# Layer 0 right-neighbour tap as one block-diagonal matmul, with rescheduled image loads and stores and split inverse-transform evacuation

A Trainium2 kernel in raw Bass, reviewed for correctness before it was run.

## The reference

~~~python
import numpy as np
import jax
import jax.numpy as jnp
def _softmax(x, axis=-1):
    return jax.nn.softmax(x, axis=axis)
def _gelu(x):
    return jax.nn.gelu(x, approximate=True)
def _silu(x):
    return jax.nn.silu(x)
def _sigmoid(x):
    return jax.nn.sigmoid(x)
def _layernorm(x, axis=-1, eps=1e-5):
    m = jnp.mean(x, axis=axis, keepdims=True)
    v = jnp.var(x, axis=axis, keepdims=True)
    return (x - m) / jnp.sqrt(v + eps)
def _scatter_add(tgt, idx, src, axis=0):
    return tgt.at[idx].add(src)
def _segment_sum(src, seg, n):
    return jax.ops.segment_sum(src, seg, n)
kernel_name = 'mk_conv_preact_d2_conv_nchw32_c6f2e0'
def setup_inputs(seed: int = 0):
    np.random.seed(seed)
    _w = jnp.asarray
    def _rec_inputs():
        import jax
        import jax.numpy as jnp
        _gk = jax.random.key(seed)
        x = -0.000125 + 0.9999 * jax.random.normal(jax.random.fold_in(_gk, 1), (16, 32, 256, 256), jnp.float32)
        return x
    x = _rec_inputs()
    def _L0_conv_setup():
        import jax, jax.numpy as jnp
        import numpy as np
        B, C_IN, C_OUT, H, W = (16, 32, 32, 256, 256)
        M1, M2 = (32, 32)
        def _combi_forward(x, conv_w, conv_b, w1r, w1i, w2r, w2i):
            zrow = jnp.zeros_like(x[:, :, :1, :])
            zcol = jnp.zeros_like(x[:, :, :, :1])
            dh = jnp.concatenate([x[:, :, 1:, :] - x[:, :, :-1, :], zrow], axis=2)
            dw = jnp.concatenate([x[:, :, :, 1:] - x[:, :, :, :-1], zcol], axis=3)
            feats = jnp.concatenate([x, dh, dw], axis=1)
            diff_out = jnp.einsum('bchw,oc->bohw', feats, conv_w) + conv_b[None, :, None, None]
            xf = jnp.fft.rfft2(x, axes=(-2, -1))
            w1 = w1r + 1j * w1i
            w2 = w2r + 1j * w2i
            top = jnp.einsum('bixy,ioxy->boxy', xf[:, :, :M1, :M2], w1)
            bot = jnp.einsum('bixy,ioxy->boxy', xf[:, :, -M1:, :M2], w2)
            out_ft = jnp.zeros((B, C_OUT, H, W // 2 + 1), dtype=xf.dtype)
            out_ft = out_ft.at[:, :, :M1, :M2].set(top)
            out_ft = out_ft.at[:, :, -M1:, :M2].set(bot)
            fno_out = jnp.fft.irfft2(out_ft, s=(H, W), axes=(-2, -1))
            return diff_out + fno_out
        key = jax.random.key(seed)
        ks = jax.random.split(key, 7)
        scale = 1.0 / (C_IN * C_OUT)
        return {'x': jax.random.normal(ks[0], (B, C_IN, H, W), dtype=jnp.float32), 'conv_w': jax.random.normal(ks[1], (C_OUT, 3 * C_IN), dtype=jnp.float32) * (1.0 / np.sqrt(3 * C_IN)), 'conv_b': jax.random.normal(ks[2], (C_OUT,), dtype=jnp.float32) * 0.01, 'w1r': jax.random.normal(ks[3], (C_IN, C_OUT, M1, M2), dtype=jnp.float32) * scale, 'w1i': jax.random.normal(ks[4], (C_IN, C_OUT, M1, M2), dtype=jnp.float32) * scale, 'w2r': jax.random.normal(ks[5], (C_IN, C_OUT, M1, M2), dtype=jnp.float32) * scale, 'w2i': jax.random.normal(ks[6], (C_IN, C_OUT, M1, M2), dtype=jnp.float32) * scale}
    _L0_conv_all = _L0_conv_setup()
    _L0_conv_in = {k: v for k, v in _L0_conv_all.items() if k in ('conv_w', 'conv_b', 'w1r', 'w1i', 'w2r', 'w2i', )}
    del _L0_conv_all
    def _L1_conv_setup():
        import jax, jax.numpy as jnp
        import numpy as np
        STRIDE = (1, 1)
        PADDING = (1, 1)
        key = jax.random.key(seed)
        k1, k2, k3 = jax.random.split(key, 3)
        x = jax.random.normal(k1, (8, 32, 512, 512), dtype=jnp.float32)
        weight = jax.random.uniform(k2, (32, 32, 3, 3), dtype=jnp.float32)
        bias = jax.random.uniform(k3, (32,), dtype=jnp.float32)
        return {'x': x, 'weight': weight, 'bias': bias}
    _L1_conv_all = _L1_conv_setup()
    _L1_conv_in = {k: v for k, v in _L1_conv_all.items() if k in ('weight', 'bias', )}
    del _L1_conv_all
    return {
        "x": x,
        "L0_conv_conv_w": _L0_conv_in["conv_w"],
        "L0_conv_conv_b": _L0_conv_in["conv_b"],
        "L0_conv_w1r": _L0_conv_in["w1r"],
        "L0_conv_w1i": _L0_conv_in["w1i"],
        "L0_conv_w2r": _L0_conv_in["w2r"],
        "L0_conv_w2i": _L0_conv_in["w2i"],
        "L1_conv_weight": _L1_conv_in["weight"],
        "L1_conv_bias": _L1_conv_in["bias"],
    }
def reference(x, L0_conv_conv_w, L0_conv_conv_b, L0_conv_w1r, L0_conv_w1i, L0_conv_w2r, L0_conv_w2i, L1_conv_weight, L1_conv_bias):
    import jax
    import jax.numpy as jnp
    def _L0_conv_ref(x, conv_w, conv_b, w1r, w1i, w2r, w2i):
        import jax, jax.numpy as jnp
        import numpy as np
        B, C_IN, C_OUT, H, W = (16, 32, 32, 256, 256)
        M1, M2 = (32, 32)
        def _combi_forward(x, conv_w, conv_b, w1r, w1i, w2r, w2i):
            zrow = jnp.zeros_like(x[:, :, :1, :])
            zcol = jnp.zeros_like(x[:, :, :, :1])
            dh = jnp.concatenate([x[:, :, 1:, :] - x[:, :, :-1, :], zrow], axis=2)
            dw = jnp.concatenate([x[:, :, :, 1:] - x[:, :, :, :-1], zcol], axis=3)
            feats = jnp.concatenate([x, dh, dw], axis=1)
            diff_out = jnp.einsum('bchw,oc->bohw', feats, conv_w) + conv_b[None, :, None, None]
            xf = jnp.fft.rfft2(x, axes=(-2, -1))
            w1 = w1r + 1j * w1i
            w2 = w2r + 1j * w2i
            top = jnp.einsum('bixy,ioxy->boxy', xf[:, :, :M1, :M2], w1)
            bot = jnp.einsum('bixy,ioxy->boxy', xf[:, :, -M1:, :M2], w2)
            out_ft = jnp.zeros((B, C_OUT, H, W // 2 + 1), dtype=xf.dtype)
            out_ft = out_ft.at[:, :, :M1, :M2].set(top)
            out_ft = out_ft.at[:, :, -M1:, :M2].set(bot)
            fno_out = jnp.fft.irfft2(out_ft, s=(H, W), axes=(-2, -1))
            return diff_out + fno_out
        return _combi_forward(x, conv_w, conv_b, w1r, w1i, w2r, w2i)
    def _L1_conv_ref(x, weight, bias):
        import jax, jax.numpy as jnp
        import numpy as np
        STRIDE = (1, 1)
        PADDING = (1, 1)
        out = jax.lax.conv_general_dilated(x, weight, window_strides=STRIDE, padding=[(PADDING[0], PADDING[0]), (PADDING[1], PADDING[1])], dimension_numbers=('NCHW', 'OIHW', 'NCHW'))
        out = out + bias[None, :, None, None]
        return out
    def _gn(v, G=16, eps=1e-5):
        B_, C_, H_, W_ = v.shape
        g = v.reshape(B_, G, C_ // G, H_, W_)
        m = jnp.mean(g, axis=(2, 3, 4), keepdims=True)
        s = jnp.var(g, axis=(2, 3, 4), keepdims=True)
        return ((g - m) / jnp.sqrt(s + eps)).reshape(v.shape)
    def _ln_c(v, eps=1e-6):
        m = jnp.mean(v, axis=1, keepdims=True)
        s = jnp.var(v, axis=1, keepdims=True)
        return (v - m) / jnp.sqrt(s + eps)
    def _ln_t(v, eps=1e-5):
        m = jnp.mean(v, axis=-1, keepdims=True)
        s = jnp.var(v, axis=-1, keepdims=True)
        return (v - m) / jnp.sqrt(s + eps)
    def _to_tokens(v):
        B_, C_, H_, W_ = v.shape
        return v.reshape(B_, C_, H_ * W_).transpose(0, 2, 1)
    def _from_tokens(t, like):
        B_, C_, H_, W_ = like.shape
        return t.transpose(0, 2, 1).reshape(B_, C_, H_, W_)
    x = x + _L0_conv_ref(_gn(x), L0_conv_conv_w, L0_conv_conv_b, L0_conv_w1r, L0_conv_w1i, L0_conv_w2r, L0_conv_w2i)
    x = x + _L1_conv_ref(_gn(x), L1_conv_weight, L1_conv_bias)
    return x
_drawn_inputs = setup_inputs
def setup_inputs(seed=0):
    import zlib
    import numpy as np
    out = dict(_drawn_inputs(seed))
    spreads = {}
    factors = {'L0_conv_conv_b': 8.0,
     'L0_conv_w1r': 33.582,
     'L0_conv_w1i': 33.396,
     'L0_conv_w2r': 33.763,
     'L0_conv_w2i': 33.734}
    for name, (base, spread) in spreads.items():
        noise = np.random.default_rng([zlib.crc32(name.encode()), seed]).standard_normal(out[name].shape)
        drawn = base * np.exp(spread * noise) if base else spread * noise
        out[name] = jnp.asarray(drawn.astype(out[name].dtype))
    for name, factor in factors.items():
        out[name] = (out[name] * factor).astype(out[name].dtype)
    return out
~~~

## The kernel before

This version passed the check below.

Parts that the change does not touch are left out, as marked.

~~~python
from contextlib import ExitStack
import numpy as np
import concourse.bass as bass
from concourse import mybir
F32 = mybir.dt.float32
F16 = mybir.dt.float16
ALU = mybir.AluOpType
ACT = mybir.ActivationFunctionType
AX_X = mybir.AxisListType.X
B, C, H, W = 16, 32, 256, 256
M1, M2 = 32, 32
P = 128
EPS = 1e-5
CC = 4
NQ = C // CC
NG = CC // 2
NK = M1 + 1
KS = 4
KP = -(-NK // KS) * KS
KQ = KP // KS
YK = NK + KP
AHEAD = 4
NHI = 4
CA = 3
ND = 4 * KS
TQ = 4
NT = M1 // TQ
MJ = 4
MM = M2 // MJ
J = 4
GC = 4
NC = H // (J * GC)
RING = 4
GR = RING * GC
WP = W + 4
X0 = 2
NP = 3
NQD = NC // RING
IP = 4
PER = NC + IP + NC
SH = 128.0
SF = 4096.0
SY = 8.0
SW = 16384.0
def tables():
# ... lines 46 to 69 left out
    return {"t_fwd_h": np.ascontiguousarray(th), "t_fwd_w": np.ascontiguousarray(tw),
            "t_inv_h": inv_h.astype(np.float32), "t_inv_w": iw.astype(np.float32),
            "t_mats": mats.astype(np.float32)}
def wait(eng, sem, count):
    if not (isinstance(count, int) and count <= 0):
        eng.wait_ge(sem, count)
def program(nc, x, cw, cb, w1r, w1i, w2r, w2i, w3, b3, t_fwd_h, t_fwd_w, t_inv_h, t_inv_w, t_mats, out):
    stat_d = nc.dram_tensor("stat_scratch", [B, 2, C], F32).ap()
    modes_d = nc.dram_tensor("modes_scratch", [MJ, 2, B, 2, M1, MM * C], F32).ap()
    with ExitStack() as ctx:
        gmax = ctx.enter_context(nc.sbuf_tensor("gmax", [P, 1], F32))
        mats = ctx.enter_context(nc.sbuf_tensor("mats", [P, 3, P], F32))
        with ExitStack() as both:
            modes = both.enter_context(nc.sbuf_tensor("modes", [P, B, KS, M1 // KS, M2], F32))
# ... lines 84 to 86 left out
def spectra(nc, x, t_fwd_h, t_fwd_w, t_mats, mats, modes, stat_d):
    N = B * NQ
    with ExitStack() as ctx:
        def sb(name, shape, dt):
            return ctx.enter_context(nc.sbuf_tensor(f"sp_{name}", shape, dt))
        def sem(name):
            return ctx.enter_context(nc.semaphore(f"sp_{name}"))
# ... lines 94 to 113 left out
        ps_y = [ctx.enter_context(nc.psum_tensor(f"ps_y{i}", [P, 512], F32)) for i in range(4)]
        ps_x = ctx.enter_context(nc.psum_tensor("ps_x", [P, 3, 512], F32))
        ps_s = ctx.enter_context(nc.psum_tensor("ps_s", [P, 2, 256], F32))
# ... lines 117 to 139 left out
        def _(sp):
            sp.dma_start(th[:], t_fwd_h).then_inc(tables_in, 16)
            sp.dma_start(tw[:], t_fwd_w).then_inc(tables_in, 16)
            sp.dma_start(mats[:], t_mats).then_inc(tables_in, 16)
            def load(b, q):
                sp.dma_start(xt[q][:].rearrange("p c a w -> p (c a) w"),
                             x[b, CC * q:CC * (q + 1)].rearrange("c (a p) w -> p (c a) w", a=2)).then_inc(x_in[q], 16)
# ... lines 147 to 254 left out
        LINKS = 7
# ... lines 256 to 354 left out
        def _(pe):
            pe.wait_ge(tables_in, 48)
            pe.wait_ge(ready, 3)
            def mean(b, q, i):
                pe.wait_ge(stats_in, 2 * (NQ * b + q) + i + 1)
                nc.tensor.matmul(ps_s[:, i, 0:NG], mats[:, 1, :], (mv[:, :, 0], vv[:])[i],
                                 start=True, stop=True).then_inc(stats_out, 1)
            def along_h(b, q, wh):
                n = NQ * b + q
# ... lines 364 to 408 left out
def mixing(nc, w1r, w1i, w2r, w2i, modes, modes_d, gmax):
    with ExitStack() as ctx:
        def sb(name, shape, dt):
            return ctx.enter_context(nc.sbuf_tensor(f"mx_{name}", shape, dt))
        def sem(name):
            return ctx.enter_context(nc.semaphore(f"mx_{name}"))
# ... lines 415 to 418 left out
        ps = [[ctx.enter_context(nc.psum_tensor(f"ps_m{i}{t}", [P, 512], F32)) for t in range(2)] for i in range(4)]
# ... lines 420 to 426 left out
        STORES = 16 * 2
# ... lines 428 to 437 left out
        def _(sp):
            def load(k, slot):
                for part, src, t0 in ((0, w1r, TQ * k), (1, w1i, TQ * k),
                                      (2, w2r, M1 - TQ - TQ * k), (3, w2i, M1 - TQ - TQ * k)):
                    sp.dma_start(w[slot][32 * part:32 * part + 32], src[:, :, bass.ds(t0, TQ), :]).then_inc(w_in[slot], 16)
            def store(k, slot):
                sp.wait_ge(g_out, TQ * k + TQ)
                for s in range(2):
# ... lines 446 to 489 left out
        def _(dve):
            def largest(k, slot):
                dve.wait_ge(g_out, TQ * k + TQ)
                dve.wait_ge(max_own, 2 * k + 1)
                nc.vector.tensor_reduce(top[:], g[slot][:].rearrange("p s t k -> p (s t k)"), AX_X, ALU.max,
                                        apply_absolute_value=True).then_inc(max_own, 1)
                dve.wait_ge(max_own, 2 * k + 2)
                nc.vector.tensor_tensor(gmax[:], gmax[:], top[:], ALU.max).then_inc(max_own, 1)
            def body(h, slot):
                k = 2 * h + slot
# ... lines 500 to 505 left out
                if not (isinstance(k, int) and k == 0):
                    largest(k - 1, 1 - slot)
            nc.vector.memset(gmax[:], 0.0).then_inc(max_own, 1)
            each_step(dve, body)
            largest(NT - 1, 1)
            dve.wait_ge(max_own, 2 * NT + 1)
        @block.tensor
        def _(pe):
            def body(h, slot):
                pe.wait_ge(w_in[slot], 64 * h + 64)
                for t in range(TQ):
# ... lines 517 to 520 left out
                    nc.tensor.matmul(ps[t][0][0:32, 511:512], xx[t % 2][:, 0].rearrange("p r b -> p (r b)"),
                                     xx[t % 2][:, 0, 0, 0:1], start=True, stop=True)
                    for m in range(MM):
                        for s in range(2):
                            rows = slice(64 * s, 64 * s + 64)
                            for j in range(MJ):
                                ky = MM * j + m
                                last = nc.tensor.matmul(
                                    ps[t][s][32 * j:32 * j + 32, C * m:C * (m + 1)],
                                    xx[t % 2][rows, ky].rearrange("p r b -> p (r b)"),
                                    w[slot][rows, :, TQ - 1 - t if s else t, ky], start=True, stop=True)
                    last.then_inc(mixed, 1)
            each_step(pe, body)
def images(nc, x, cw, cb, w3, b3, t_inv_h, t_inv_w, mats, gmax, stat_d, modes_d, out):
    with ExitStack() as ctx:
        def sb(name, shape, dt):
            return ctx.enter_context(nc.sbuf_tensor(f"im_{name}", shape, dt))
        def sem(name):
            return ctx.enter_context(nc.semaphore(f"im_{name}"))
        win = [sb(f"win{a}", [P, 2, GR, WP], F16) for a in range(2)]
        mid = [sb(f"mid{a}", [P, 2, GR, WP], F16) for a in range(2)]
        x1 = sb("x1", [P, H // J, W], F32)
        hn = [sb(f"hn{i}", [P, GC, W + 1], F32) for i in range(2)]
        gi = sb("gi", [P, H, C], F16)
        gm = sb("gm", [P, M2, C], F32)
        ih = sb("ih", [P, 2, H], F32)
        iw = sb("iw", [P, 2, W], F16)
        lw0 = sb("lw0", [P, 2, 2, 2, C], F16)
        lw1 = sb("lw1", [P, 2, 2, 3, C], F16)
        bs = sb("bs", [P, 2 * NC, 6], F32)
        sc0 = sb("sc0", [P, B, 2], F32)
        scc = sb("scc", [P, 2], F32)
        sc1 = sb("sc1", [P, 2], F32)
        mv = sb("mv", [P, 2], F32)
        mc = sb("mc", [P, 1], F32)
        pad = sb("pad", [P, 1], F32)
        dm = sb("dm", [P, 1], F32)
# ... lines 558 to 566 left out
        ps = ctx.enter_context(nc.psum_tensor("ps", [P, 2 * NP, 512], F32))
        ps_s = ctx.enter_context(nc.psum_tensor("ps_s3", [P, 512], F32))
# ... lines 569 to 575 left out
                             rows(x, b, kq, j)[r]).then_inc(x_in[j], 16)
        def load_modes(sp, b):
            for r in range(2):
                sp.dma_start(gm[64 * r:64 * r + 64].rearrange("p (j m) o -> p j (m o)", j=MJ),
                             modes_d[:, r, b].rearrange("j s k n -> (s k) j n")).then_inc(gm_in, 16)
        def first_loads(sp):
            load_modes(sp, 0)
            for j in range(2):
                start_load(sp, 0, 0, j)
        setup(nc, cw, cb, w3, b3, t_inv_h, t_inv_w, mats, gmax, stat_d, win, mid, ih, iw, lw0, lw1,
              sc0, eps, b3p, dc, q, ps_s, first_loads)
        h_out = sem("hn_out")
        hi_out = sem("win_hi")
        lo_out = sem("win_lo")
        mid_in = [[sem(f"mid_in{a}{i}") for i in range(RING)] for a in range(2)]
        below = [sem("below0"), sem("below1")]
        above = sem("above1")
        conv = [sem("conv0"), sem("conv1")]
        inv_ps = sem("inv_ps")
        inv_hi = sem("inv_hi")
        inv_lo = sem("inv_lo")
        bn_out = sem("bn_out")
        x1_out = sem("x1_out")
# ... lines 599 to 608 left out
        def copies(a, slot):
            g0 = GC * slot
            r = [(mid[a][64:128, :, g0:g0 + GC, :], win[a][0:64, :, g0:g0 + GC, :])]
            if slot < RING - 1:
                r.append((mid[a][0:64, :, g0 + 1:g0 + GC + 1, :], win[a][64:128, :, g0:g0 + GC, :]))
# ... lines 614 to 628 left out
        def _(sp):
            def step_over():
                sp.sem_inc(stepped, 1)
            def load(b, kq, j):
                wait(sp, x_in[j], 16 * J * (NQD * b + kq))
                step_over()
                wait(sp, o_st[j], 16 * J * (NQD * (b - 1) + kq + 1))
                start_load(sp, b, kq, j)
            def store(b, kq, j):
                sp.wait_ge(o_out, NC * b + RING * kq + 2 * j + 2)
                step_over()
                for r in range(J):
                    sp.dma_start(rows(out, b, kq, j)[r],
                                 x1[32 * r:32 * r + 32, bass.ds(4 * GC * kq + 2 * GC * j, 2 * GC), :]
                                 ).then_inc(o_st[j], 16)
            def shift(a, b, kq, slot):
                if not (isinstance(kq, int) and kq == 0 and slot < 3):
                    sp.wait_ge(conv[a], 2 * NC * b + 2 * (RING * kq + slot - RING + 1) + 1)
                    step_over()
                sp.wait_ge(lo_out, 2 * NC * b + NC * a + RING * kq + slot + 1)
                for dst, src in copies(a, slot):
                    sp.dma_start(dst, src).then_inc(mid_in[a][slot], 16)
            def body(b, last=False):
                shift(0, b, 0, 3)
                if not last:
                    wait(sp, inv_ps, IP * (b + 1))
                    load_modes(sp, b + 1)
                for j in range(2):
                    load(b, NQD - 1, j)
                with sp.Fori(1, NQD) as kq:
                    for slot in range(RING):
                        shift(0, b, kq, slot)
                sp.wait_ge(conv[0], 2 * NC * b + 2 * (NC - RING + 1))
                for r0 in (64, 96):
                    sp.dma_start(mid[0][r0:r0 + 32, :, 0:1, :], win[0][96:128, :, GR - 1:GR, :]).then_inc(below[0], 16)
                wait(sp, conv[1], 2 * NC * b)
                sp.dma_start(mid[1][0:64, :, 0:1, :], zeros[0:64]).then_inc(above, 16)
                for slot in range(RING):
                    shift(1, b, 0, slot)
                for slot in range(RING):
                    shift(1, b, 1, slot)
                    if slot % 2:
                        store(b, 0, slot // 2)
                with sp.Fori(2, NQD) as kq:
                    for slot in range(RING):
                        shift(1, b, kq, slot)
                        if slot % 2:
                            if not last:
                                load(b + 1, kq - 2, slot // 2)
                            store(b, kq - 1, slot // 2)
                sp.dma_start(mid[1][64:128, :, 0:1, :], zeros[64:128]).then_inc(below[1], 16)
                if not last:
                    shift(0, b + 1, 0, 0)
                    shift(0, b + 1, 0, 1)
                    load(b + 1, NQD - 2, 0)
                store(b, NQD - 1, 0)
                if not last:
                    shift(0, b + 1, 0, 2)
                    load(b + 1, NQD - 2, 1)
                store(b, NQD - 1, 1)
            sp.wait_ge(zeroed, 1)
            for slot in range(3):
                shift(0, 0, 0, slot)
            for kq in range(1, NQD - 1):
                for j in range(2):
                    load(0, kq, j)
            peeled(sp, body)
            for i in range(2):
                sp.wait_ge(o_st[i], 16 * J * B * NQD)
        @block.gpsimd
        def _(pool):
            nc.gpsimd.memset(zeros[:], 0.0).then_inc(zeroed, 1)
            def body(b, last=False):
                for n in range(2 * NC):
                    a, k = divmod(n, NC)
                    g0 = GC * k % GR
                    pool.wait_ge(hi_out, 2 * NC * b + n + 1)
                    nc.gpsimd.tensor_tensor(win[a][:, 1, g0:g0 + GC, X0:X0 + W + 1 - a], hn[n % 2][:, :, 0:W + 1 - a],
                                            win[a][:, 0, g0:g0 + GC, X0:X0 + W + 1 - a], ALU.subtract
                                            ).then_inc(lo_out, 1)
            peeled(pool, body)
        @block.scalar
        def _(act):
            def produce(a, b, k):
                n = 2 * NC * b + NC * a + k
                g0 = GC * k % GR
                wait(act, lo_out, n - 1)
                wait(act, conv[a], 2 * NC * b + max(0, 2 * (k - RING + 1)))
                wd = W + 1 - a
                if a == 0:
                    act.wait_ge(x_in[k // 2 % 2], 16 * J * (NQD * b + k // RING + 1))
                    s, t = scc[:, 0:1], scc[:, 1:2]
                    nc.scalar.activation(hn[k % 2][:, :, 0:W], x1[:, GC * k:GC * (k + 1)], ACT.Identity, bias=t, scale=s).then_inc(h_out, 1)
                    nc.scalar.activation(hn[k % 2][:, :, W:W + 1], x1[:, GC * k:GC * (k + 1), W - 1:W], ACT.Identity,
                                         bias=t, scale=s).then_inc(h_out, 1)
                    act.wait_ge(h_out, 3 * NC * b + 2 * k + 2)
                else:
                    nc.scalar.activation(hn[k % 2][:, :, 0:W], x1[:, GC * k:GC * (k + 1)], ACT.Identity,
                                         bias=sc1[:, 1:2], scale=sc1[:, 0:1]).then_inc(h_out, 1)
                    act.wait_ge(h_out, 3 * NC * b + 2 * NC + k + 1)
                nc.scalar.copy(win[a][:, 0, g0:g0 + GC, X0:X0 + wd], hn[k % 2][:, :, 0:wd]).then_inc(hi_out, 1)
            def invert(b, i, slot):
                act.wait_ge(inv_ps, IP * b + i + 1)
                for h in range(2):
                    last = nc.scalar.copy(
                        gi[0:64, :, 8 * i + h:8 * i + 8:2].rearrange("p h o -> p o h"),
                        ps[64 * h:64 * h + 64, 2 * slot:2 * slot + 2].rearrange("p a (c h) -> p (a c) h", c=2))
                last.then_inc(inv_hi, 1)
            def body(b, last=False):
                nc.scalar.copy(scc[:], sc0[:, b:b + 1, :] if isinstance(b, int) else sc0[:, bass.ds(b, 1), :]).then_inc(scc_out, 1)
                act.wait_ge(scc_out, b + 1)
                for k in range(NC):
                    produce(0, b, k)
                if not last:
                    invert(b + 1, 0, (IP + NC) % NP)
                act.wait_ge(mean_out, 2 * b + 2)
                nc.scalar.activation(sd[:], ps_s[:, 1:2], ACT.Sqrt, bias=eps[:, 0:1], scale=SH ** -2).then_inc(std_out, 1)
                act.wait_ge(norm_out, b + 1)
                for k in range(NC):
                    produce(1, b, k)
                    if not last and 1 <= k < IP:
                        invert(b + 1, k, (IP + NC + k) % NP)
            for i in range(IP):
                invert(0, i, i % NP)
            peeled(act, body)
        LINKS = 9
        @block.vector
        def _(dve):
            def invert(b, i, slot):
                dve.wait_ge(inv_hi, IP * b + i + 1)
                for h in range(2):
                    last = nc.vector.tensor_tensor(
                        gi[64:128, :, 8 * i + h:8 * i + 8:2].rearrange("p h o -> p o h"),
                        ps[64 * h:64 * h + 64, 2 * slot:2 * slot + 2].rearrange("p a (c h) -> p (a c) h", c=2),
                        gi[0:64, :, 8 * i + h:8 * i + 8:2].rearrange("p h o -> p o h"), ALU.subtract)
                last.then_inc(inv_lo, 1)
            def constant_mode(b):
                dve.wait_ge(gm_in, 32 * b + 32)
                nc.vector.tensor_tensor(gm[0:1, 0, :], gm[0:1, 0, :], dc[:], ALU.add).then_inc(gm_dc, 1)
            def evacuate(a, b, k):
                i = IP + (NC + IP) * a + k
                slot = i % NP
                dve.wait_ge(conv[a], 2 * NC * b + 2 * k + 2)
                banks = ps[:, 2 * slot:2 * slot + 2, :].rearrange("p a w -> p (a w)")
                if a == 0:
                    nc.vector.scalar_tensor_tensor(
# ... lines 775 to 777 left out
                    for h in range(2):
                        last = nc.vector.bn_stats(bs[:, 2 * k + h, :],
                                                  x1[:, GC * k + 2 * h:GC * k + 2 * h + 2].rearrange("p g w -> p (g w)"))
                    last.then_inc(bn_out, 1)
                else:
                    nc.vector.scalar_tensor_tensor(
                        out=x1[:, GC * k:GC * (k + 1)].rearrange("p g w -> p (g w)"), in0=banks, scalar=q[:, 1:2],
                        in1=x1[:, GC * k:GC * (k + 1)].rearrange("p g w -> p (g w)"), op0=ALU.mult, op1=ALU.add
                        ).then_inc(o_out, 1)
            def statistics(b):
                m = LINKS * b
                dve.wait_ge(bn_out, NC * b + NC)
                nc.vector.tensor_copy(pad[:], bs[:, 0, 0:1])
                nc.vector.bn_aggr(mv[:], bs[:].rearrange("p n s -> p (n s)")).then_inc(own, 1)
                dve.wait_ge(own, m + 1)
                nc.vector.tensor_tensor(mc[:], mv[:, 0:1], b3p[:], ALU.subtract).then_inc(mean_in, 1)
                dve.wait_ge(mean_in, 2 * b + 1)
                dve.wait_ge(mean_out, 2 * b + 1)
                nc.vector.tensor_tensor(dm[:], mc[:], ps_s[:, 0:1], ALU.subtract).then_inc(own, 1)
                dve.wait_ge(own, m + 2)
                nc.vector.scalar_tensor_tensor(out=vv[:], in0=dm[:], scalar=dm[:, 0:1], in1=mv[:, 1:2],
                                               op0=ALU.mult, op1=ALU.add).then_inc(mean_in, 1)
                dve.wait_ge(std_out, b + 1)
                nc.vector.tensor_scalar(hv[:], ps_s[:, 1:2], 0.5 / SH ** 2, 0.5 * EPS / SH ** 2, ALU.mult, ALU.add
                                        ).then_inc(own, 1)
                nc.vector.reciprocal(rs[:], sd[:]).then_inc(own, 1)
                nc.vector.tensor_tensor(ns[:], b3p[:], ps_s[:, 0:1], ALU.add).then_inc(own, 1)
                dve.wait_ge(own, m + 5)
                nc.vector.tensor_scalar(dm[:], ns[:], -1.0, None, ALU.mult).then_inc(own, 1)
                nc.vector.tensor_tensor(hv[:], hv[:], rs[:], ALU.mult).then_inc(own, 1)
                dve.wait_ge(own, m + 7)
                nc.vector.scalar_tensor_tensor(out=rs[:], in0=sd[:], scalar=0.5, in1=hv[:], op0=ALU.mult, op1=ALU.add
                                               ).then_inc(own, 1)
                dve.wait_ge(own, m + 8)
                nc.vector.reciprocal(sc1[:, 0:1], rs[:]).then_inc(own, 1)
                dve.wait_ge(own, m + 9)
                nc.vector.tensor_tensor(sc1[:, 1:2], dm[:], sc1[:, 0:1], ALU.mult).then_inc(norm_out, 1)
            def body(b, last=False):
                for k in range(NC):
                    evacuate(0, b, k)
                    if k == 0 and not last:
                        constant_mode(b + 1)
                statistics(b)
                if not last:
                    for i in range(IP):
                        invert(b + 1, i, (IP + NC + i) % NP)
                for k in range(NC):
                    evacuate(1, b, k)
            constant_mode(0)
            for i in range(IP):
                invert(0, i, i % NP)
            peeled(dve, body)
        @block.tensor
        def _(pe):
            def moving(a, buf, hl, g, dx):
                g %= GR
                c = slice(X0 + dx, X0 + dx + W)
                if g + 2 <= GR:
                    return [(0, 2, buf[a][:, hl, g:g + 2, c])]
                return [(0, 1, buf[a][:, hl, g:g + 1, c]), (1, 1, buf[a][:, hl, 0:1, c])]
            def chunk_ready(a, b, k):
                if k < NC:
                    pe.wait_ge(mid_in[a][k % RING], mid_count(a, b, k // RING, k % RING))
                else:
                    pe.wait_ge(below[a], (32 if a == 0 else 16) * (b + 1))
                if a == 1 and k == 0:
                    pe.wait_ge(above, 16 * (b + 1))
            def layer0(b, p):
                k = p // 2
                bank = bank_of(IP + k) + p % 2
                if p % 2 == 0:
                    chunk_ready(0, b, k)
                    if k >= NP:
                        pe.wait_ge(x1_out, NC * b + k - NP + 1)
                    elif isinstance(b, int) and b == 0:
                        pe.wait_ge(inv_lo, IP - NP + k + 1)
                    else:
                        pe.wait_ge(o_out, NC * b + k - NP + 1)
                else:
                    chunk_ready(0, b, k + 1)
                if p == 0:
                    pe.wait_ge(inv_lo, IP * (b + 1))
                g = 2 * p
                for dx in range(2):
                    for wl, xl in ((0, 0), (1, 0), (0, 1)):
                        for half, buf, gg in ((0, win, g), (1, mid, g + 1)):
                            for at, count, rhs in moving(0, buf, xl, gg, dx):
                                nc.tensor.matmul(ps[64 * half:64 * half + 64, bank, W * at:W * (at + count)],
                                                 lw0[:, wl, dx].rearrange("p m o -> p (m o)"), rhs,
                                                 start=(dx == wl == xl == at == 0), stop=False, skip_group_check=True)
                for i in range(2):
                    for hl in range(2):
                        r = J * (g + i)
                        last = nc.tensor.matmul(ps[:, bank, W * i:W * (i + 1)],
                                                gi[:, r:r + J, :].rearrange("p h o -> p (h o)"), iw[:, hl, :],
                                                start=False, stop=(i == hl == 1), skip_group_check=True)
                last.then_inc(conv[0], 1)
            def layer1(b, p, last_image):
                k = p // 2
                bank = bank_of(2 * IP + NC + k) + p % 2
                if p % 2 == 0:
                    chunk_ready(1, b, k)
                    if k >= NP:
                        pe.wait_ge(o_out, NC * b + k - NP + 1)
                    elif last_image:
                        pe.wait_ge(x1_out, NC * b + NC)
                    else:
                        pe.wait_ge(inv_lo, IP * (b + 1) + IP - NP + k + 1)
                else:
                    chunk_ready(1, b, k + 1)
                g = 2 * p
                for dx in range(3):
                    for wl, xl in ((0, 0), (1, 0), (0, 1)):
                        for j, variant, buf, gg in ((0, 0, mid, g), (1, 1, win, g), (2, 0, win, g), (3, 1, mid, g + 1)):
                            for at, count, rhs in moving(1, buf, xl, gg, dx - 1):
                                last = nc.tensor.matmul(ps[32 * j:32 * j + 32, bank, W * at:W * (at + count)],
                                                        lw1[:, wl, variant, dx, :], rhs,
# ... lines 895 to 897 left out
            def bank_of(i):
                return 2 * (i % NP)
            def invert(b, i, bank):
                if i == 0:
                    pe.wait_ge(gm_dc, b + 1)
                if i >= NP:
                    pe.wait_ge(inv_lo, IP * b + i - NP + 1)
                elif not (isinstance(b, int) and b == 0):
                    pe.wait_ge(x1_out, NC * b - NP + i + 1)
                for bk in range(2):
                    for c in range(2):
                        for t in range(4):
                            o = 8 * i + 4 * bk + 2 * c + t // 2
                            last = nc.tensor.matmul(
                                ps[32 * t:32 * t + 32, bank + bk, H * c:H * (c + 1)],
                                gm[:, :, o], ih[:, t % 2, :], start=(c == 0), stop=(c == 1), skip_group_check=True)
                last.then_inc(inv_ps, 1)
            def body(b, last=False):
                for p in range(2 * NC):
                    layer0(b, p)
                def inverts(which):
                    for i in () if last else which:
                        invert(b + 1, i, bank_of(IP + NC + i))
                inverts((0, 1))
                for i in range(2):
                    pe.wait_ge(mean_in, 2 * b + i + 1)
                    nc.tensor.matmul(ps_s[:, i:i + 1], mats[:, 0, :], (mc, vv)[i][:], start=True, stop=True
                                     ).then_inc(mean_out, 1)
                inverts((2, 3))
                for p in range(2 * NC):
                    layer1(b, p, last)
            for i in range(IP):
                invert(0, i, bank_of(i))
            peeled(pe, body)
def setup(nc, cw, cb, w3, b3, t_inv_h, t_inv_w, mats, gmax, stat_d, win, mid, ih, iw, lw0, lw1,
          sc0, eps, b3p, dc, q, ps_s, first_loads):
    with ExitStack() as ctx:
        def sb(name, shape, dt):
            return ctx.enter_context(nc.sbuf_tensor(f"su_{name}", shape, dt))
        def sem(name):
            return ctx.enter_context(nc.semaphore(f"su_{name}"))
        c0 = sb("c0", [P, 3, C], F32)
        c1 = sb("c1", [P, C, 9], F32)
        t0 = sb("t0", [P, 3, C], F32)
        z = sb("z", [P, 3 * C], F32)
        h0 = sb("h0", [P, 2, 3, C], F16)
        h1 = sb("h1", [P, 2, 9, C], F16)
        fw = sb("fw", [P, W], F32)
        mx = sb("mx", [P, 3], F32)
# ... lines 947 to 951 left out
        LOADS = 16 * (6 * J + 4)
# ... lines 953 to 959 left out
        def _(sp):
            n = 0
            with nc.allow_non_contiguous_dma("weights are gathered once"):
                for j in range(J):
                    s = slice(32 * j, 32 * j + 32)
                    for t in range(3):
                        sp.dma_start(c0[s, t, :], cw[:, C * t:C * (t + 1)].rearrange("o c -> c o")).then_inc(loaded, 16)
                    sp.dma_start(c1[s], w3.rearrange("o c y x -> c o (y x)")).then_inc(loaded, 16)
                    sp.dma_start(sc0[s], stat_d.rearrange("b t c -> c b t")).then_inc(loaded, 16)
                    sp.dma_start(b3p[s], b3.rearrange("(c u) -> c u", u=1)).then_inc(loaded, 16)
                    n += 6
            sp.dma_start(ih[:], t_inv_h).then_inc(loaded, 16)
            sp.dma_start(fw[:], t_inv_w).then_inc(loaded, 16)
            sp.dma_start(cbr[:, 0, :], cb.rearrange("(u c) -> u c", u=1)).then_inc(loaded, 16)
            sp.dma_start(cbr[:, 1, :], b3.rearrange("(u c) -> u c", u=1)).then_inc(loaded, 16)
            assert 16 * (n + 4) == LOADS
            first_loads(sp)
            sp.wait_ge(loaded, LOADS)
        @block.gpsimd
        def _(pool):
            for t in (*win, *mid):
                last = nc.gpsimd.memset(t[:].rearrange("p a g w -> p (a g w)"), 0.0)
                last.then_inc(cleared, 1)
        @block.tensor
        def _(pe):
            pe.wait_ge(max_row, 1)
            for i in range(3):
                nc.tensor.matmul(ps_s[0:1, P * i:P * (i + 1)], mx[:, i:i + 1], mats[:, 2, :], start=True, stop=True
                                 ).then_inc(max_ps, 1)
            pe.wait_ge(max_row, 2)
            nc.tensor.matmul(ps_s[:, 384:387], ones[0:1, :], row[0:1, 0:3], start=True, stop=True).then_inc(max_ps, 1)
        @block.vector
        def _(dve):
            count = [0]
            def link(ins):
                count[0] += 1
                ins.then_inc(own, 1)
                dve.wait_ge(own, count[0])
            V = nc.vector
            V.memset(eps[:], EPS / SH ** 2)
            V.memset(ones[:], 1.0)
            V.memset(lw0[:].rearrange("p a b c d -> p (a b c d)"), 0.0)
            V.memset(lw1[:].rearrange("p a b c d -> p (a b c d)"), 0.0)
            dve.wait_ge(loaded, LOADS)
            link(V.tensor_tensor(cbr[:, 2, :], cbr[:, 0, :], cbr[:, 1, :], ALU.add))
            link(V.tensor_scalar(dc[:], cbr[:, 2, :], float(H * W), None, ALU.mult))
            link(V.tensor_tensor(z[:, 0:C], c0[:, 0, :], c0[:, 1, :], ALU.subtract))
            link(V.tensor_tensor(t0[:, 0, :], z[:, 0:C], c0[:, 2, :], ALU.subtract))
            link(V.tensor_copy(t0[:, 1:3, :], c0[:, 1:3, :]))
            link(V.memset(mx[:], 0.0))
            link(V.tensor_reduce(mx[0:1, 2:3], cbr[:, 2, :], AX_X, ALU.max, apply_absolute_value=True))
            link(V.scalar_tensor_tensor(out=mx[:, 2:3], in0=gmax[:], scalar=128.0 / (H * W), in1=mx[:, 2:3],
                                        op0=ALU.mult, op1=ALU.add))
            link(V.tensor_reduce(mx[:, 0:1], t0[:].rearrange("p t o -> p (t o)"), AX_X, ALU.max, apply_absolute_value=True))
            link(V.tensor_reduce(mx[:, 1:2], c1[:].rearrange("p o t -> p (o t)"), AX_X, ALU.max, apply_absolute_value=True))
            V.tensor_scalar(mx[:], mx[:], 1e-30, None, ALU.max).then_inc(max_row, 1)
            dve.wait_ge(max_ps, 3)
# ... lines 1017 to 1026 left out
            link(V.tensor_scalar(q[:, 3:4], q[:, 3:4], SH / SW, None, ALU.mult))
            link(V.tensor_scalar(ih[:], ih[:], iq[:, 2:3], None, ALU.mult))
            link(V.tensor_scalar(t0[:], t0[:], iq[:, 0:1], None, ALU.mult))
            link(V.tensor_scalar(c1[:], c1[:], iq[:, 1:2], None, ALU.mult))
            link(V.tensor_scalar(fw[:], fw[:], q[:, 3:4], None, ALU.mult))
            link(V.tensor_copy(iw[:, 0, :], fw[:]))
            link(V.tensor_tensor(iw[:, 1, :], fw[:], iw[:, 0, :], ALU.subtract))
            link(V.tensor_copy(h0[:, 0], t0[:]))
            link(V.tensor_tensor(h0[:, 1], t0[:], h0[:, 0], ALU.subtract))
            link(V.tensor_copy(h1[:, 0], c1[:].rearrange("p o t -> p t o")))
            link(V.tensor_tensor(h1[:, 1], c1[:].rearrange("p o t -> p t o"), h1[:, 0], ALU.subtract))
            for m in range(2):
                for blk, tap, dx in ((m, 0, 0), (m + 1, 1, 0), (m, 2, 1)):
                    s = slice(32 * blk, 32 * blk + 32)
                    link(V.tensor_copy(lw0[s, :, dx, m, :], h0[s, :, tap, :]))
            for variant in range(2):
                for dy in range(3):
                    s = slice(32 * (dy + 1 - variant), 32 * (dy + 2 - variant))
                    link(V.tensor_copy(lw1[s, :, variant, :, :], h1[s, :, 3 * dy:3 * dy + 3, :]))
_INS = ["x", "L0_conv_conv_w", "L0_conv_conv_b", "L0_conv_w1r", "L0_conv_w1i", "L0_conv_w2r", "L0_conv_w2i",
        "L1_conv_weight", "L1_conv_bias"]
def kernel(**inputs):
    import numpy as _np
    import concourse.bacc as _bacc
    from concourse import mybir as _mybir
    from concourse.bass_utils import run_bass_kernel_spmd as _run
    nc = _bacc.Bacc("TRN2", target_bir_lowering=False, num_devices=1)
    arrays, args = {}, []
    data = {name: inputs[name] for name in _INS}
    data.update(tables())
    for name, a in data.items():
        a = _np.ascontiguousarray(a)
        arrays[f"in_{name}_dram"] = a
        args.append(nc.dram_tensor(f"in_{name}_dram", a.shape, _mybir.dt.from_np(a.dtype), kind="ExternalInput").ap())
    args.append(nc.dram_tensor("out_0_dram", (B, C, H, W), _mybir.dt.float32, kind="ExternalOutput").ap())
# ... lines 1062 to 1065 left out
~~~

## The change

The right-neighbour tap of layer 0 needs no row from another block, so it moves out of `lw0` into a block-diagonal weight `lwr`. All four row blocks then come from `win` in one 128-column matmul instead of two 64-column ones. The loads of the third and fourth quarters of an image are interleaved with the second round of shifts, and the tail of each image issues three shifts and then its last two stores. ScalarE and VectorE split the evacuation of the first inverse blocks into halves that fill the waits of the statistics chain.

~~~diff
--- before.py
+++ after.py
@@ -544,9 +544,10 @@
         gi = sb("gi", [P, H, C], F16)
         gm = sb("gm", [P, M2, C], F32)
         ih = sb("ih", [P, 2, H], F32)
         iw = sb("iw", [P, 2, W], F16)
-        lw0 = sb("lw0", [P, 2, 2, 2, C], F16)
+        lw0 = sb("lw0", [P, 2, 2, C], F16)
+        lwr = sb("lwr", [P, 2, J, C], F16)
         lw1 = sb("lw1", [P, 2, 2, 3, C], F16)
         bs = sb("bs", [P, 2 * NC, 6], F32)
         sc0 = sb("sc0", [P, B, 2], F32)
         scc = sb("scc", [P, 2], F32)
@@ -581,9 +582,9 @@
         def first_loads(sp):
             load_modes(sp, 0)
             for j in range(2):
                 start_load(sp, 0, 0, j)
-        setup(nc, cw, cb, w3, b3, t_inv_h, t_inv_w, mats, gmax, stat_d, win, mid, ih, iw, lw0, lw1,
+        setup(nc, cw, cb, w3, b3, t_inv_h, t_inv_w, mats, gmax, stat_d, win, mid, ih, iw, lw0, lwr, lw1,
               sc0, eps, b3p, dc, q, ps_s, first_loads)
         h_out = sem("hn_out")
         hi_out = sem("win_hi")
         lo_out = sem("win_lo")
@@ -652,16 +653,16 @@
                 shift(0, b, 0, 3)
                 if not last:
                     wait(sp, inv_ps, IP * (b + 1))
                     load_modes(sp, b + 1)
-                for j in range(2):
-                    load(b, NQD - 1, j)
-                with sp.Fori(1, NQD) as kq:
+                for slot in range(RING):
+                    shift(0, b, 1, slot)
+                    load(b, NQD - 2 + slot // 2, slot % 2)
+                with sp.Fori(2, NQD) as kq:
                     for slot in range(RING):
                         shift(0, b, kq, slot)
                 sp.wait_ge(conv[0], 2 * NC * b + 2 * (NC - RING + 1))
-                for r0 in (64, 96):
-                    sp.dma_start(mid[0][r0:r0 + 32, :, 0:1, :], win[0][96:128, :, GR - 1:GR, :]).then_inc(below[0], 16)
+                sp.dma_start(mid[0][64:96, :, 0:1, :], win[0][96:128, :, GR - 1:GR, :]).then_inc(below[0], 16)
                 wait(sp, conv[1], 2 * NC * b)
                 sp.dma_start(mid[1][0:64, :, 0:1, :], zeros[0:64]).then_inc(above, 16)
                 for slot in range(RING):
                     shift(1, b, 0, slot)
@@ -677,22 +678,17 @@
                                 load(b + 1, kq - 2, slot // 2)
                             store(b, kq - 1, slot // 2)
                 sp.dma_start(mid[1][64:128, :, 0:1, :], zeros[64:128]).then_inc(below[1], 16)
                 if not last:
-                    shift(0, b + 1, 0, 0)
-                    shift(0, b + 1, 0, 1)
-                    load(b + 1, NQD - 2, 0)
-                store(b, NQD - 1, 0)
-                if not last:
-                    shift(0, b + 1, 0, 2)
-                    load(b + 1, NQD - 2, 1)
-                store(b, NQD - 1, 1)
+                    for slot in range(3):
+                        shift(0, b + 1, 0, slot)
+                for j in range(2):
+                    store(b, NQD - 1, j)
             sp.wait_ge(zeroed, 1)
             for slot in range(3):
                 shift(0, 0, 0, slot)
-            for kq in range(1, NQD - 1):
-                for j in range(2):
-                    load(0, kq, j)
+            for j in range(2):
+                load(0, 1, j)
             peeled(sp, body)
             for i in range(2):
                 sp.wait_ge(o_st[i], 16 * J * B * NQD)
         @block.gpsimd
@@ -726,43 +722,48 @@
                     nc.scalar.activation(hn[k % 2][:, :, 0:W], x1[:, GC * k:GC * (k + 1)], ACT.Identity,
                                          bias=sc1[:, 1:2], scale=sc1[:, 0:1]).then_inc(h_out, 1)
                     act.wait_ge(h_out, 3 * NC * b + 2 * NC + k + 1)
                 nc.scalar.copy(win[a][:, 0, g0:g0 + GC, X0:X0 + wd], hn[k % 2][:, :, 0:wd]).then_inc(hi_out, 1)
-            def invert(b, i, slot):
+            def invert(b, i, slot, halves=(0, 1)):
                 act.wait_ge(inv_ps, IP * b + i + 1)
-                for h in range(2):
+                for h in halves:
                     last = nc.scalar.copy(
                         gi[0:64, :, 8 * i + h:8 * i + 8:2].rearrange("p h o -> p o h"),
                         ps[64 * h:64 * h + 64, 2 * slot:2 * slot + 2].rearrange("p a (c h) -> p (a c) h", c=2))
-                last.then_inc(inv_hi, 1)
+                if h:
+                    last.then_inc(inv_hi, 1)
             def body(b, last=False):
                 nc.scalar.copy(scc[:], sc0[:, b:b + 1, :] if isinstance(b, int) else sc0[:, bass.ds(b, 1), :]).then_inc(scc_out, 1)
                 act.wait_ge(scc_out, b + 1)
                 for k in range(NC):
                     produce(0, b, k)
                 if not last:
                     invert(b + 1, 0, (IP + NC) % NP)
+                    invert(b + 1, 1, (IP + NC + 1) % NP, halves=(0,))
                 act.wait_ge(mean_out, 2 * b + 2)
                 nc.scalar.activation(sd[:], ps_s[:, 1:2], ACT.Sqrt, bias=eps[:, 0:1], scale=SH ** -2).then_inc(std_out, 1)
+                if not last:
+                    invert(b + 1, 1, (IP + NC + 1) % NP, halves=(1,))
                 act.wait_ge(norm_out, b + 1)
                 for k in range(NC):
                     produce(1, b, k)
-                    if not last and 1 <= k < IP:
-                        invert(b + 1, k, (IP + NC + k) % NP)
+                    if not last and 2 <= k + 1 < IP:
+                        invert(b + 1, k + 1, (IP + NC + k + 1) % NP)
             for i in range(IP):
                 invert(0, i, i % NP)
             peeled(act, body)
         LINKS = 9
         @block.vector
         def _(dve):
-            def invert(b, i, slot):
+            def invert(b, i, slot, halves=(0, 1)):
                 dve.wait_ge(inv_hi, IP * b + i + 1)
-                for h in range(2):
+                for h in halves:
                     last = nc.vector.tensor_tensor(
                         gi[64:128, :, 8 * i + h:8 * i + 8:2].rearrange("p h o -> p o h"),
                         ps[64 * h:64 * h + 64, 2 * slot:2 * slot + 2].rearrange("p a (c h) -> p (a c) h", c=2),
                         gi[0:64, :, 8 * i + h:8 * i + 8:2].rearrange("p h o -> p o h"), ALU.subtract)
-                last.then_inc(inv_lo, 1)
+                if h:
+                    last.then_inc(inv_lo, 1)
             def constant_mode(b):
                 dve.wait_ge(gm_in, 32 * b + 32)
                 nc.vector.tensor_tensor(gm[0:1, 0, :], gm[0:1, 0, :], dc[:], ALU.add).then_inc(gm_dc, 1)
             def evacuate(a, b, k):
@@ -783,9 +784,9 @@
                     nc.vector.scalar_tensor_tensor(
                         out=x1[:, GC * k:GC * (k + 1)].rearrange("p g w -> p (g w)"), in0=banks, scalar=q[:, 1:2],
                         in1=x1[:, GC * k:GC * (k + 1)].rearrange("p g w -> p (g w)"), op0=ALU.mult, op1=ALU.add
                         ).then_inc(o_out, 1)
-            def statistics(b):
+            def statistics(b, meanwhile):
                 m = LINKS * b
                 dve.wait_ge(bn_out, NC * b + NC)
                 nc.vector.tensor_copy(pad[:], bs[:, 0, 0:1])
                 nc.vector.bn_aggr(mv[:], bs[:].rearrange("p n s -> p (n s)")).then_inc(own, 1)
@@ -796,8 +797,9 @@
                 nc.vector.tensor_tensor(dm[:], mc[:], ps_s[:, 0:1], ALU.subtract).then_inc(own, 1)
                 dve.wait_ge(own, m + 2)
                 nc.vector.scalar_tensor_tensor(out=vv[:], in0=dm[:], scalar=dm[:, 0:1], in1=mv[:, 1:2],
                                                op0=ALU.mult, op1=ALU.add).then_inc(mean_in, 1)
+                meanwhile()
                 dve.wait_ge(std_out, b + 1)
                 nc.vector.tensor_scalar(hv[:], ps_s[:, 1:2], 0.5 / SH ** 2, 0.5 * EPS / SH ** 2, ALU.mult, ALU.add
                                         ).then_inc(own, 1)
                 nc.vector.reciprocal(rs[:], sd[:]).then_inc(own, 1)
@@ -816,12 +818,15 @@
                 for k in range(NC):
                     evacuate(0, b, k)
                     if k == 0 and not last:
                         constant_mode(b + 1)
-                statistics(b)
+                def first_half():
+                    if not last:
+                        invert(b + 1, 0, (IP + NC) % NP, halves=(0,))
+                statistics(b, first_half)
                 if not last:
                     for i in range(IP):
-                        invert(b + 1, i, (IP + NC + i) % NP)
+                        invert(b + 1, i, (IP + NC + i) % NP, halves=(0, 1) if i else (1,))
                 for k in range(NC):
                     evacuate(1, b, k)
             constant_mode(0)
             for i in range(IP):
@@ -838,9 +843,9 @@
             def chunk_ready(a, b, k):
                 if k < NC:
                     pe.wait_ge(mid_in[a][k % RING], mid_count(a, b, k // RING, k % RING))
                 else:
-                    pe.wait_ge(below[a], (32 if a == 0 else 16) * (b + 1))
+                    pe.wait_ge(below[a], 16 * (b + 1))
                 if a == 1 and k == 0:
                     pe.wait_ge(above, 16 * (b + 1))
             def layer0(b, p):
                 k = p // 2
@@ -857,15 +862,19 @@
                     chunk_ready(0, b, k + 1)
                 if p == 0:
                     pe.wait_ge(inv_lo, IP * (b + 1))
                 g = 2 * p
-                for dx in range(2):
-                    for wl, xl in ((0, 0), (1, 0), (0, 1)):
-                        for half, buf, gg in ((0, win, g), (1, mid, g + 1)):
-                            for at, count, rhs in moving(0, buf, xl, gg, dx):
-                                nc.tensor.matmul(ps[64 * half:64 * half + 64, bank, W * at:W * (at + count)],
-                                                 lw0[:, wl, dx].rearrange("p m o -> p (m o)"), rhs,
-                                                 start=(dx == wl == xl == at == 0), stop=False, skip_group_check=True)
+                for wl, xl in ((0, 0), (1, 0), (0, 1)):
+                    for half, buf, gg in ((0, win, g), (1, mid, g + 1)):
+                        for at, count, rhs in moving(0, buf, xl, gg, 0):
+                            nc.tensor.matmul(ps[64 * half:64 * half + 64, bank, W * at:W * (at + count)],
+                                             lw0[:, wl].rearrange("p m o -> p (m o)"), rhs,
+                                             start=(wl == xl == at == 0), stop=False, skip_group_check=True)
+                for wl, xl in ((0, 0), (1, 0), (0, 1)):
+                    for at, count, rhs in moving(0, win, xl, g, 1):
+                        nc.tensor.matmul(ps[:, bank, W * at:W * (at + count)],
+                                         lwr[:, wl].rearrange("p m o -> p (m o)"), rhs,
+                                         start=False, stop=False, skip_group_check=True)
                 for i in range(2):
                     for hl in range(2):
                         r = J * (g + i)
                         last = nc.tensor.matmul(ps[:, bank, W * i:W * (i + 1)],
@@ -928,9 +937,9 @@
                     layer1(b, p, last)
             for i in range(IP):
                 invert(0, i, bank_of(i))
             peeled(pe, body)
-def setup(nc, cw, cb, w3, b3, t_inv_h, t_inv_w, mats, gmax, stat_d, win, mid, ih, iw, lw0, lw1,
+def setup(nc, cw, cb, w3, b3, t_inv_h, t_inv_w, mats, gmax, stat_d, win, mid, ih, iw, lw0, lwr, lw1,
           sc0, eps, b3p, dc, q, ps_s, first_loads):
     with ExitStack() as ctx:
         def sb(name, shape, dt):
             return ctx.enter_context(nc.sbuf_tensor(f"su_{name}", shape, dt))
@@ -997,9 +1006,10 @@
                 dve.wait_ge(own, count[0])
             V = nc.vector
             V.memset(eps[:], EPS / SH ** 2)
             V.memset(ones[:], 1.0)
-            V.memset(lw0[:].rearrange("p a b c d -> p (a b c d)"), 0.0)
+            V.memset(lw0[:].rearrange("p a b c -> p (a b c)"), 0.0)
+            V.memset(lwr[:].rearrange("p a b c -> p (a b c)"), 0.0)
             V.memset(lw1[:].rearrange("p a b c d -> p (a b c d)"), 0.0)
             dve.wait_ge(loaded, LOADS)
             link(V.tensor_tensor(cbr[:, 2, :], cbr[:, 0, :], cbr[:, 1, :], ALU.add))
             link(V.tensor_scalar(dc[:], cbr[:, 2, :], float(H * W), None, ALU.mult))
@@ -1035,11 +1045,14 @@
             link(V.tensor_tensor(h0[:, 1], t0[:], h0[:, 0], ALU.subtract))
             link(V.tensor_copy(h1[:, 0], c1[:].rearrange("p o t -> p t o")))
             link(V.tensor_tensor(h1[:, 1], c1[:].rearrange("p o t -> p t o"), h1[:, 0], ALU.subtract))
             for m in range(2):
-                for blk, tap, dx in ((m, 0, 0), (m + 1, 1, 0), (m, 2, 1)):
+                for blk, tap in ((m, 0), (m + 1, 1)):
                     s = slice(32 * blk, 32 * blk + 32)
-                    link(V.tensor_copy(lw0[s, :, dx, m, :], h0[s, :, tap, :]))
+                    link(V.tensor_copy(lw0[s, :, m, :], h0[s, :, tap, :]))
+            for j in range(J):
+                s = slice(32 * j, 32 * j + 32)
+                link(V.tensor_copy(lwr[s, :, j, :], h0[s, :, 2, :]))
             for variant in range(2):
                 for dy in range(3):
                     s = slice(32 * (dy + 1 - variant), 32 * (dy + 2 - variant))
                     link(V.tensor_copy(lw1[s, :, variant, :, :], h1[s, :, 3 * dy:3 * dy + 3, :]))
~~~

## The check

The check is the build for the chip, then a run in the instruction-level simulator with its race detector on. The run must end, and the outputs must be finite and agree with the reference within bounds. The ways it can end:

A. it passes
B. a data race: two accesses to the same memory (SBUF, PSUM or DRAM) that nothing orders, a PSUM bank conflict among them
C. a semaphore race: a wait that different increments can meet, or an increment or clear that is not ordered with a wait and can change what the wait sees
D. deadlock or hang: instructions wait on each other for ever, whether the build finds the cycle, the simulator stops, or the run times out
E. NaN or inf turns up in an output or on the way
F. wrong values: finite, but they differ from the reference by more than the check allows
G. a read of memory that was never written or still holds another tile's data, or an access out of bounds
H. the build refuses the kernel: no space, an operand or instruction that the hardware rules do not allow, or a check of the builder such as low-precision accumulation
I. the chip stops the program with an error

## The review, before the run

**Layer 0 arithmetic.** `lwr[s, :, j, :]` holds tap 2 on its own 32-row block. `ps[:, bank, ...]` puts row block j on partitions 32j, the layout that the `gi` matmul already uses. The `start` matmuls of both halves come first and cover all four quadrants, and the `lwr` matmuls accumulate. `g` is even, so `moving(0, win, xl, g, 1)` never splits. Safe.

**The smaller `below[0]` copy.** Only `mid[0][64:96]` is written. Partitions 96 to 127 of group 0 keep finite rows of group 48, and `lw0` is zero there. PE has already waited on `mid_in` for them. One DMA gives 16 per image, matching `16 * (b + 1)`. Safe.

**Win and mid reuse.** ACT still waits `conv[0]` before refilling, and PE reads `win` only after `mid_in`, which follows `lo_out`. Safe.

**Split inverts.** `inv_hi` and `inv_lo` rise only on half 1, after half 0 in the same engine's order. Inverts 0 to 3 of the next image use slots 2, 0, 1, 2. PE's fourth invert waits for `inv_lo` of the first, which now follows both DVE halves. `ps_s` is a separate bank. Safe.

**Deadlock.** Before Sqrt, ACT needs inverts 0 and 1, which PE issues before the mean matmuls. DVE needs `inv_hi` only after sending `vv`. SP's shift of chunks 4 to 7 needs only quarter 1, which is already loaded. The three shifts before `store(b, NQD - 1, j)` need no store. No cycle.

**Space.** `lwr` and the smaller `lw0` add a net 256 bytes per partition, on roughly 175 KiB by the visible tensors. Fine.

**`x_in[j]`.** Every load first waits for all earlier loads on that semaphore, so only one batch of four DMAs is in flight. Safe.

**`o_st[j]`: least trusted.** A store is four DMAs adding 64 in total to `o_st[j]`. The store itself waits only on `o_out`. What kept two stores from sharing the semaphore in flight was the load placed before each store:

- `load(b+1, 0, j)` waits for store 0 before store 1 goes out.
- `load(b+1, 1, j)` waits for store 1 before store 2 goes out.
- Formerly `load(b + 1, NQD - 2, j)` waited for store 2 before `store(b, NQD - 1, j)` went out.

The change moves that third load into the next image's body. SP now issues `store(b, 2, j)` and later, after the three shifts, `store(b, 3, j)`, with no wait on `o_st[j]` between the two stores. The shifts wait on `lo_out`, which says nothing about the completion of `store(b, 2, j)`.

With numbers for b = 0: SP then reaches `load(1, 2, 0)`, which executes `wait(sp, o_st[j], 16 * J * (NQD * (b - 1) + kq + 1))`, that is `o_st[0] >= 192`. Store 1 is known complete at 128. Stores 2 and 3 have both been issued and can raise the semaphore to 256. The 64 needed can come from any mix of their eight DMAs, for example three of store 2 and one of store 3.

The load could therefore overwrite quarter 2 of `x1` while a DMA of `store(0, 2, 0)` still reads it. The Trainium skill's DMA page states that two DMAs in flight on one semaphore can meet each other's wait, and that a shared queue does not order their completion. `load(1, 2, 1)` has the same exposure on `o_st[1]`.

In simulated time store 2 probably lands early, so values would be right. The race detector judges ordering, however, and nothing else waits on store 2. The last image's stores are harmless because only the full total is waited for after them. The natural report is an ambiguous semaphore wait, with the `x1` overwrite as its data-race form.

Chances: A 16, B 17, C 59, D 3, E 1, F 2, G 1, H 1, I 0.

Forecast: C

## The result

The version passed the check.

## Which parts matter

Each of these was run through the same check:

- the change without its part at lines 662 to 694 (from `for r0 in (64, 96):`) of the kernel before: failed with a data race ("RaceCondition: Single-core race (core 0) / WRITE(im_x1) without proper synchronization with prior op WRITE(im_x1) that updates im_x1_in0 to 144, but this WRITE only waited on im_x1_in0 >= 128. Both are SDMA packets (numbered per (queue, engine) ring, over the whole run, in the order their producers registered them): prior is packets on HWDGE queue of SP (qSPDynamicHW) engines 0,1,2,3,4,5,6,7,8,9,10,11,12,13,14,15 (#488 on engine 0); current is packets on HWDGE queue of SP (qSPDynamicHW) engines 0,1,2,3,4,5,6,7,8,9,10,11,12,13,14,15 (#503 on engine 0): sa")
- the change without its part at lines 730 to 750 (from `def invert(b, i, slot):`) of the kernel before: passed the check

## Why

The version passed, so the accesses in the rearranged DMA schedule are ordered closely enough for the detector. The riskiest place is `o_st[j]`, since `store(b, NQD - 1, j)` no longer follows a load that waits for `store(b, 2, j)`.

**Stores on `o_st[j]`.** A path through the store's own wait still orders the two stores, with NQD = 4, RING = 4 and NC = 16.

For j = 0, `sp.wait_ge(o_out, NC * b + RING * kq + 2 * j + 2)` needs 16b + 14, so `evacuate(1, b, 13)` must be done. That waits for `conv[1]` at 32b + 28, which is layer 1's p = 27. An odd p calls `chunk_ready(1, b, k + 1)`, here chunk 14, and so waits for `mid_in[1][2]` of quarter 3. Those copies come from `shift(1, b, 3, 2)`. In the trip kq = 3 SP issues them after `store(b, kq - 1, slot // 2)` at slot 1, which is `store(b, 2, 0)`.

For j = 1 the wait is 16b + 16, so p = 31, whose chunk 16 waits for `below[1]`. SP issues that DMA after `store(b, 2, 1)`.

The Trainium skill's page "DMA: Bandwidth & Descriptors" says that a completion increment lands only after every earlier write from the same SDMA engine. It also says that a DMA whose slowest dimensions divide by 16 uses all 16 engines. The stores span 32 partitions, the visible copies and the `below[1]` DMA 64. Full counts on `mid_in[1][2]` and `below[1]` therefore imply that the matching earlier store has finished. Only then can the next store on that semaphore be issued. At `load(b + 1, 2, j)` the count 64(4b + 3) cannot then be met by a mix of the two stores.

Moving `store(b, 2, 0)` below the slot 2 shift, or issuing `store(b, 2, j)` from another engine's queue, would break or weaken this path (not run).

**Loads of quarter 2.** Here a run decides. Without the part from `for r0 in (64, 96):`, the old prologue issues `load(0, 2, 0)` and the new body issues it again at slot 0. Both wait for `x_in[0]` at 64 · 2 = 128. For image 0 the `o_st` count is negative, so `wait` skips it. The first DMA of the earlier load raises the semaphore to 144. The tool reports exactly that: an update to 144 against a wait of only 128. The shortened prologue and tail must go with the new loads in the body.

**`below[0]`.** One DMA per image gives 16, and `chunk_ready` now waits for `16 * (b + 1)`. Keeping the old 32 with one DMA would leave PE waiting in image 0 for an increment that SP issues only in image 1 (not run). Partitions 96–127 of that group meet zero rows of `lw0` and hold finite data.

**Split inverts.** The next image's inverts use slots 2, 0, 1, 2. `inv_hi` and `inv_lo` rise only after half 1. PE issues inverts 0 and 1 before the mean matmuls, so ACT's early waits end. Reverting the ScalarE side alone also passed, so its split is scheduling rather than correctness. The DVE split was not tested apart.

**Layer 0.** The `lwr` matmuls follow the `start` matmuls of both halves and add into all four row blocks.

The evidence does not settle how the detector reached its verdict on `o_st`. Its message compares the value that a prior update reached with the value waited for.

## On a chip

The pass leaves open whether the last two stores on each `o_st[j]` stay apart on silicon, where their order rests on the strongly ordered semaphore write and the 16-engine split. The Trainium skill's DMA page states both, but no chip run of this kernel is shown.

## The review in hindsight

The forecast of C was wrong. It was right that SP has no wait on `o_st[j]` between the two stores and that `lo_out` says nothing about the completion of `store(b, 2, j)`. The step that failed is "The 64 needed can come from any mix of their eight DMAs", which rests on "nothing else waits on store 2".

The review had noted that the store waits on `o_out`, and assumed without tracing it that this wait was unrelated to the earlier store. Followed back, 16b + 14 leads to p = 27 and `chunk_ready(1, b, k + 1)`. From there it leads to the copies of `shift(1, b, 3, 2)`, which stand after `store(b, 2, 0)` in SP's loop. 16b + 16 leads to `below[1]`, issued after `store(b, 2, 1)`.

The review used the DMA page's warning about a shared semaphore, but not its statement that an increment follows all earlier writes of its engine. The layer 0 arithmetic, `below[0]`, the split inverts and the deadlock check came out right.

## What to carry to other kernels

When a wait disappears between two DMAs that share a semaphore, trace the later DMA's remaining waits back through every engine before calling the two unordered. Check whether one of those waits needs the full count of a 16-engine DMA issued after the earlier one on the same queue, since that count lands after the earlier writes of those engines. Where a DMA depends on an earlier one, the rule for kernel authors is still a wait on the earlier DMA's own semaphore. When loads move from a prologue or tail into a loop body, count each load once per image: the run with the old prologue and tail kept loaded one quarter twice, and the detector reported it as a data race.
